# A change to a kernel

A Trainium2 kernel in raw Bass. Each change is traced through the code before it is run; then its result is given, and at the end why.

## The inputs

The reference program's inputs, by name, type and shape:

~~~text
x: float32 [64, 128, 128]
adj: float32 [128, 128]
L0_gnn_Wg0: float32 [128, 128]
L0_gnn_bg0: float32 [128]
L0_gnn_Wg1: float32 [128, 128]
L0_gnn_bg1: float32 [128]
L0_gnn_Wih: float32 [4, 512, 128]
L0_gnn_Whh: float32 [4, 512, 128]
L0_gnn_bih: float32 [4, 512]
L0_gnn_bhh: float32 [4, 512]
L1_gnn_W: float32 [128, 128]
L1_gnn_a: float32 [256, 1]
L2_gnn_Wqkv: float32 [128, 384]
L2_gnn_Wo: float32 [128, 128]
L3_gnn_W1: float32 [128, 128]
L3_gnn_b1: float32 [128]
L3_gnn_W2: float32 [128, 128]
L3_gnn_b2: float32 [128]
~~~

## The kernel

This version passes the check below. Parts that the changes do not touch are left out, as marked.

~~~python
from contextlib import ExitStack
import numpy as np
import concourse.bass as bass
from concourse import mybir
F32 = mybir.dt.float32
BF16 = mybir.dt.bfloat16
U32 = mybir.dt.uint32
ALU = mybir.AluOpType
ACT = mybir.ActivationFunctionType
AX = mybir.AxisListType
P = 128
B = 64
D = 128
GB = 4
NG = B // GB
W4 = GB * D
SKIPS = 4
ALPHA = 0.2
NEG = -1e30
EPS = 1e-5
BATCH = {1: 4, 2: 8, 3: 8, 4: 16}
STEPS = P - 2
POINTS = (32, 64, 64)
KB = 16
NB = P // 2 // KB
PACE = (5, 4, 4)
TWIST_PACE = 6
def ds(a, n):
    return slice(a, a + n)
def v4(t, s, f):
    return t[:, 0:s * 2 * f].rearrange("p (s c f) -> p s c f", s=s, c=2)
class Chain:
    def __init__(self, eng, sem, base=0):
        self.eng, self.sem, self.n = eng, sem, base
    def note(self, ins):
        self.n += 1
        ins.then_inc(self.sem, 1)
        return self.n
    def __call__(self, ins):
        self.eng.wait_ge(self.sem, self.note(ins))
STATS_AT = 0
PRE_AT = 6
FINISH_AT = 8
GRAPH_AT = 10
LSTM_AT = GRAPH_AT + 2 * NG + 1
def gates(s):
    return (0, 2, 1, 3) if s else (0, 2, 3)
class Unit:
    def __init__(self, p, it, s, h):
        self.p, self.it, self.s, self.h = p, it, s, h
        self.gb, self.nw = BATCH[p], P // p
        self.n = self.gb * self.nw
        self.b0 = (2 * it + h) * self.gb
# ... lines 54 to 80 left out
UNITS = timetable()
GATES_AT, PRODUCT_AT, FINISH_UNIT_AT = {}, {}, {}
# ... lines 83 to 87 left out
FIRST_MIXER_STEPS = max(STEPS, UNITS[-1].finish_at + 1)
N_GATES = UNITS[-1].k0 + len(gates(UNITS[-1].s))
HALVES = 2 * (NG + 1)
GAT_H, ATT_H = 0, HALVES + 2
N_HALVES = ATT_H + HALVES + 1
SLOTS = [("gat", k) for k in range(-1, NG + 1)] + [("root", 3)] + [("att", k) for k in range(-1, NG + 1)] + [("root", 4)]
def needs(slot):
    kind, k = slot
    if kind == "root":
        return (ATT_H if k == 3 else N_HALVES + 1) - 1
    h0 = GAT_H if kind == "gat" else ATT_H
    return h0 + (2 * k + 2 if k < NG else 2 * NG - 1)
def block_ends():
    ends, h = [], 0
    for ps in range(len(POINTS)):
        for b in range(NB):
            h += sum(1 for s in range(b * KB, (b + 1) * KB) if s % PACE[ps] == PACE[ps] - 1)
            ends.append(h)
        h += 2
    return ends
def slot_of_block(n):
    reach = block_ends()[n] + (0 if n % NB == NB - 1 else 2)
    return max(j for j in range(len(SLOTS)) if needs(SLOTS[j]) <= reach)
HIST_AFTER = max(j for j in range(len(SLOTS)) if needs(SLOTS[j]) <= block_ends()[NB - 1] + 2)
BLOCKS_AFTER = {}
for _n in range(len(POINTS) * NB):
    BLOCKS_AFTER.setdefault(slot_of_block(_n), []).append(_n)
def build(nc, A_, out_d):
    with ExitStack() as ctx:
        sb = lambda n, s, d=F32: ctx.enter_context(nc.sbuf_tensor(n, s, d))
        sem = lambda n: ctx.enter_context(nc.semaphore(n))
        sems = lambda names: [sem(n) for n in names.split()]
        bank = [ctx.enter_context(nc.psum_tensor(f"bank{i}", [P, 512], F32)) for i in range(8)]
        ident, low, upper, sub, ones, iota_f, limit_row = [sb(n, [P, P]) for n in "ident low upper sub ones iota_f limit_row".split()]
        identb = sb("identb", [P, P], BF16)
        half, grid, limit = sb("half", [P, 1]), sb("grid", [P, POINTS[0]]), sb("limit", [P, 1])
        adj, A, A1, Ln = [sb(n, [P, P]) for n in "adj A A1 Ln".split()]
        X3 = [sb(f"X3{i}", [P, 3]) for i in range(2)]
        sa, g2 = sb("sa", [P, 3]), sb("g2", [P, 2])
        V, GAM = sb("V", [P, P]), sb("GAM", [P, P])
        col = {n: sb("col_" + n, [P, 1]) for n in (
            "deg rowsum diag pos inv dinv root p nb den rec wn sg2 c u sgm mxe mxd mnd lo w cnt1 lam mn idx ss inr lmax sign gcol").split()}
        Nm, NT, XT, VT, D_, QT, TT_ = [sb(n, [P, P]) for n in "Nm NT XT VT D_ QT TT_".split()]
        W01, de, ne2p, eneg = sb("W01", [P, 2 * P]), sb("de", [P, 2 * P]), sb("ne2p", [P, P + 1]), sb("eneg", [P, P + 1])
        d2, n2 = sb("d2", [P, P // 2, 2]), sb("n2", [P, P // 2, 2])
# ... lines 133 to 138 left out
        en8, pc, qc, esg = sb("en8", [P, 8]), sb("pc", [P, 7]), sb("qc", [P, 7]), sb("esg", [P, 7])
        X, HT = sb("X", [P, B, D]), sb("HT", [P, B, P])
        adjT, wg0, wg1, w1T, w1, wo, l3w1, l3w2 = [sb(n, [P, P]) for n in "adjT wg0 wg1 w1T w1 wo l3w1 l3w2".split()]
        brow, rs4, bg4 = sb("brow", [1, 3, P]), sb("rs4", [1, GB, P]), sb("bg4", [1, GB, P])
        wih, whh = sb("wih", [P, SKIPS, 4, P]), sb("whh", [P, SKIPS, 4, P])
        bl, bias = sb("bl", [P, 2, SKIPS * 4]), sb("bias", [P, SKIPS * 4])
        avec, wa = sb("avec", [P, 2]), sb("wa", [P, 2])
# ... lines 146 to 150 left out
        T = [[sb(f"T{i}{k}", [P, W4]) for k in range(6)] for i in range(2)]
        sm = [sb(f"sm{i}", [P, 16]) for i in range(2)]
        G = [sb(f"G{i}", [P, 4, 512]) for i in range(2)]
        C = [sb(f"C{i}", [P, 512]) for i in range(2)]
        H = [sb(f"H{i}", [P, 512]) for i in range(2)]
        HTf = HT[:, :, :].rearrange("p b t -> p (b t)")
        DL = [g[:, :, :].rearrange("p a b -> p (a b)") for g in G]
        PB = [HTf[:, ds(2304 * i, 2304)] for i in range(2)]
        prod = HTf[:, ds(4608, 2048)]
        c_adj, x_in, w_in = sems("c_adj x_in w_in")
        out_done = [sem("out_done0"), sem("out_done1")]
        s_pool, s_const, identb_ready = sems("s_pool s_const identb_ready")
        deg_ps, dinv_in, dinv_rt, dinv_rep, ln_r, ln_t = sems("deg_ps dinv_in dinv_rt dinv_rep ln_r ln_t")
        x_ready, oh_ready, s_ready, gx_ready, sa_ready, root_ready, v_ready, vr_ready, p_ready, kk_ready, gam_ready, w_ready, wr_ready = sems(
            "x_ready oh_ready s_ready gx_ready sa_ready root_ready v_ready vr_ready p_ready kk_ready gam_ready w_ready wr_ready")
        td_in, td_rep, wy_ps, wy_sb, wy_v = sems("td_in td_rep wy_ps wy_sb wy_v")
        m_ready, dl_ready, p_done, pr_ready, sgn_ready, sum_ps, hist_in, hist_ps = sems(
            "m_ready dl_ready p_done pr_ready sgn_ready sum_ps hist_in hist_ps")
        lam_rdy, lam_ps, nrm_in, nrm_rt, z_rdy, z_ps, y_rdy, u_ps, u_sb = sems("lam_rdy lam_ps nrm_in nrm_rt z_rdy z_ps y_rdy u_ps u_sb")
        ch_e, ch_r, ch_n = sems("ch_e ch_r ch_n")
        stats_in, rstd_rt, ln_rdy, pre_pe, pre_sb = sems("stats_in rstd_rt ln_rdy pre_pe pre_sb")
        a_h, a_s0, a_u1, a_s1, a_h1, a_s2, a_u2, a_s3, a_out = [sem("a_" + n) for n in "h s0 u1 s1 h1 s2 u2 s3 out".split()]
        l_pe, l_act, l_ig, l_c, l_t, l_h = [sem("l_" + n) for n in "pe act ig c t h".split()]
        st_T, st_x = sem("st_T"), sem("st_x")
        g_h, g_T, g_hT, g_w, g_wh, g_m, g_e, g_PT, g_pT, g_o, g_x = [sem("g_" + n) for n in "h T hT w wh m e PT pT o x".split()]
        q_h, q_T, q_hT, q_g, q_gT, q_s, q_v, q_vs, q_m, q_e, q_PT, q_pT, q_o, q_x = [sem("q_" + n) for n in "h T hT g gT s v vs m e PT pT o x".split()]
        r_h, r_s0, r_a, r_s1, r_hid, r_s2, r_o2, r_s3, r_out = [sem("r_" + n) for n in "h s0 a s1 hid s2 o2 s3 out".split()]
        blk = ctx.enter_context(nc.Block())
        def half4(t):
            return t[:, :].rearrange("p (b d) -> p b d", b=GB)
        def gate_bank(k):
            return bank[2 + k % 6]
        @blk.sync
        def _(e):
            e.dma_start(adj[:, :], A_["adj"]).then_inc(c_adj, 16)
            for k in range(4):
                e.dma_start(X[:, ds(16 * k, 16), :], A_["x"][ds(16 * k, 16)].rearrange("b t d -> t b d")).then_inc(x_in, 16)
            for g in range(NG):
                e.wait_ge(r_out, g + 1)
                e.dma_start(out_d[ds(g * GB, GB)].rearrange("b t d -> t b d"), half4(T[g % 2][5])).then_inc(out_done[g % 2], 16)
            for s in out_done:
                e.wait_ge(s, 16 * NG // 2)
        @blk.gpsimd
        def _(e):
            e.memset(ones[:, :], 1.0).then_inc(s_pool, 1)
            e.memset(half[:, :], 0.5).then_inc(s_pool, 1)
            e.memset(V[:, STEPS:P], 0.0).then_inc(s_pool, 1)
            e.memset(GAM[:, STEPS:P], 0.0).then_inc(s_pool, 1)
            e.iota(iota_f[:, :], pattern=[[1, P]], base=0, channel_multiplier=0, allow_small_or_imprecise_dtypes=True).then_inc(s_pool, 1)
            e.iota(limit[:, :], pattern=[[0, 1]], base=-P, channel_multiplier=2, allow_small_or_imprecise_dtypes=True).then_inc(s_pool, 1)
            e.iota(limit_row[:, :], pattern=[[2, P]], base=-P, channel_multiplier=0, allow_small_or_imprecise_dtypes=True).then_inc(s_pool, 1)
            e.iota(grid[:, :], pattern=[[1, POINTS[0]]], base=0, channel_multiplier=POINTS[0], allow_small_or_imprecise_dtypes=True).then_inc(s_pool, 1)
            e.wait_ge(s_pool, 8)
            for t, op, base, cm, st in ((ident, ALU.is_equal, 0, 1, -1), (low, ALU.is_gt, 0, 1, -1), (upper, ALU.is_gt, 0, -1, 1), (sub, ALU.is_equal, -1, 1, -1)):
                e.affine_select(out=t[:, :], in_=ones[:, :], compare_op=op, fill=0.0, base=base, pattern=[[st, P]], channel_multiplier=cm).then_inc(s_const, 1)
            e.wait_ge(s_const, 4)
            e.tensor_copy(out=identb[:, :], in_=ident[:, :]).then_inc(identb_ready, 1)
            e.tensor_copy(out=X3[0][:, 1:2], in_=ident[:, 1:2]).then_inc(oh_ready, 1)
            e.wait_ge(dinv_in, 1)
            e.tensor_tensor(out=col["root"][:, :], in0=col["inv"][:, :], in1=half[:, :], op=ALU.pow).then_inc(dinv_rt, 1)
            e.wait_ge(dinv_rep, 1)
            for i in range(FIRST_MIXER_STEPS):
                if i < STEPS:
                    e.wait_ge(sa_ready, i + 1)
                    e.tensor_tensor(out=col["root"][:, :], in0=sa[:, 0:1], in1=half[:, :], op=ALU.pow).then_inc(root_ready, 1)
                if i < STEPS - 1:
                    e.wait_ge(gx_ready, i)
                    e.wait_ge(p_ready, i)
                    e.tensor_copy(out=X3[(i + 1) % 2][:, 1:2], in_=ident[:, ds(i + 2, 1)]).then_inc(oh_ready, 1)
                for x in PRODUCT_AT.get(i, []):
                    u, h, n = x.index, x.h, x.n
                    e.wait_ge(l_act, x.k0 + 2)
                    if u >= 2:
                        e.wait_ge(l_h, u - 1)
                    o = T[h][2] if x.s else C[h]
                    e.tensor_tensor(out=o[:, 0:n], in0=G[h][:, 0, 0:n], in1=G[h][:, 2, 0:n], op=ALU.mult).then_inc(l_ig, 1)
            for ps, f in enumerate(POINTS):
                def table(b):
                    n = ps * NB + b
                    if b == 0:
                        e.wait_ge(m_ready, ps + 1)
                    if n >= 2:
                        e.wait_ge(p_done, n - 1)
                    e.tensor_tensor(out=v4(DL[n % 2], KB, f), in0=M[:, 0:f].unsqueeze(1).unsqueeze(1).to_broadcast([P, KB, 2, f]),
                                    in1=d2[:, ds(b * KB, KB), :].unsqueeze(3).to_broadcast([P, KB, 2, f]), op=ALU.subtract).then_inc(dl_ready, 1)
                table(0)
                for b in range(NB):
                    if b < NB - 1:
                        table(b + 1)
                    n = ps * NB + b
                    e.wait_ge(p_done, n + 1)
                    if n:
                        e.wait_ge(sgn_ready, n)
                    pb = v4(PB[n % 2], KB + 2, f)
                    pr = v4(prod, KB, f)
                    if b < NB - 1:
                        e.tensor_tensor(out=pr, in0=pb[:, 1:KB + 1], in1=pb[:, 2:KB + 2], op=ALU.mult).then_inc(pr_ready, 1)
                    else:
                        e.tensor_tensor(out=pr[:, 0:KB - 1], in0=pb[:, 1:KB], in1=pb[:, 2:KB + 1], op=ALU.mult).then_inc(pr_ready, 1)
                        e.tensor_tensor(out=pr[:, KB - 1, 0], in0=pb[:, KB, 0], in1=pb[:, KB + 1, 0], op=ALU.mult).then_inc(pr_ready, 1)
            e.wait_ge(nrm_in, 1)
            e.tensor_tensor(out=col["root"][:, :], in0=col["inr"][:, :], in1=half[:, :], op=ALU.pow).then_inc(nrm_rt, 1)
        @blk.scalar
        def _(e):
# ... lines 255 to 266 left out
            def ln(g, done):
                for b in range(g * GB, (g + 1) * GB):
                    i = e.activation(T[g % 2][0][:, ds(b % GB * D, D)], X[:, b, :], ACT.Relu, bias=nbias[:, b:b + 1], scale=rstd[:, b:b + 1])
                i.then_inc(done, 1)
            def copy(dst, src, done):
                e.copy(out=dst[:, :], in_=src[:, :]).then_inc(done, 1)
            def root(n):
                e.wait_ge(stats_in, n)
                e.activation(rootv[:, :], var[:, :], ACT.Sqrt).then_inc(rstd_rt, 1)
            for i in range(FIRST_MIXER_STEPS):
# ... lines 277 to 281 left out
                if 0 <= g < NG and not odd:
                    e.wait_ge(a_s0, g + 1)
                    copy(T[g % 2][1], bank[2], a_u1)
                elif 0 <= g < NG:
                    if g + 1 < NG:
                        ln(g + 1, a_h)
                    e.wait_ge(a_s2, g + 1)
                    copy(T[g % 2][3], bank[4], a_u2)
                if i in FINISH_UNIT_AT:
# ... lines 291 to 337 left out
            for it in range(NG // 2):
# ... lines 339 to 344 left out
                for g in pair:
                    e.wait_ge(r_s1, g + 1)
                    e.activation(T[g % 2][2][:, :], bank[4 * (g % 2) + 1][:, :], ACT.Relu, bias=l3b1[:, 0:1]).then_inc(r_hid, 1)
        @blk.tensor
        def _(e):
            bc = lambda v: v.to_broadcast([P, P])
            mm = lambda out, l, r, start=True, stop=True: e.matmul(out, l, r, start=start, stop=stop)
            def each(dst, lhs, rhs, start=True):
                for b in range(GB):
                    i = mm(dst[:, ds(b * P, P)], lhs(b), rhs(b), start=start, stop=start or b == GB - 1)
                return i
            def turn(dst, src):
                for b in range(GB):
                    i = e.transpose(dst[:, ds(b * P, P)], src[:, ds(b * P, P)], ident[:, :])
                return i
            part = lambda t: (lambda b: t[:, ds(b * P, P)])
            whole = lambda t: (lambda b: t[:, :])
            e.wait_ge(c_adj, 16)
            e.wait_ge(s_const, 4)
            mm(bank[0][:, 0:1], adj[:, :], ones[:, 0:1]).then_inc(deg_ps, 1)
            e.wait_ge(dinv_rep, 1)
            mm(bank[1][:, 0:P], bc(col["dinv"][:, 0:1]), ident[:, :]).then_inc(dinv_rep, 1)
            e.wait_ge(ln_r, 1)
            e.transpose(bank[0][:, 0:P], Ln[:, :], ident[:, :]).then_inc(ln_t, 1)
            def one_off():
                e.wait_ge(w_in, 16 * 18)
                mm(bank[2][0:1, 0:P], ones[:, 0:1], adjT[:, :]).then_inc(pre_pe, 1)
                mm(bank[3][:, 0:2], w1T[:, :], avec[:, :]).then_inc(pre_pe, 1)
                mm(bank[4][:, 0:P], qkvT[:, 0, :], qkvT[:, 1, :]).then_inc(pre_pe, 1)
                mm(bank[5][:, 0:P], qkvT[:, 2, :], wo[:, :]).then_inc(pre_pe, 1)
                mm(bank[6][:, 0:P], ones[0:1, :], b2r[0:1, :]).then_inc(pre_pe, 1)
            def window(w):
                i, place = divmod(w, 3)
                g, odd = divmod(i - GRAPH_AT, 2)
                if i == PRE_AT and place == 0:
                    one_off()
                if 0 <= g < NG and not odd and place == 0:
                    if g == 0:
                        e.wait_ge(pre_sb, 7)
                    e.wait_ge(a_h, g + 1)
                    each(bank[2], part(T[g % 2][0]), whole(adjT)).then_inc(a_s0, 1)
                if 0 <= g - 1 < NG and not odd and place == 1:
                    g = g - 1
                    e.wait_ge(a_u2, g + 1)
                    e.wait_ge(a_out, g)
                    mm(bank[5][:, :], brow[0:1, 1, :], rs4[0:1, :, :], stop=False)
                    mm(bank[5][:, :], wg1[:, :], T[g % 2][3][:, :], start=False).then_inc(a_s3, 1)
                    g = g + 1
                if 0 <= g < NG and not odd and place == 2:
                    e.wait_ge(a_u1, g + 1)
                    mm(bank[3][:, :], brow[0:1, 2, :], bg4[0:1, :, :], stop=False)
                    each(bank[3], part(T[g % 2][1]), whole(wg0), start=False).then_inc(a_s1, 1)
                if 0 <= g < NG and odd and place == 1:
                    e.wait_ge(a_h1, g + 1)
                    each(bank[4], part(T[g % 2][2]), whole(adjT)).then_inc(a_s2, 1)
                for x, q in GATES_AT.get(w, []):
                    gate, k, n, h = gates(x.s)[q], x.k0 + q, x.n, x.h
                    if k == 0:
                        e.wait_ge(a_out, NG)
                    if q == 0 and x.needs is not None:
                        e.wait_ge(l_h, x.needs + 1)
                    if q == 0 and x.s:
                        e.wait_ge(l_h, x.index - 1)
                    if k >= 6:
                        e.wait_ge(l_act, k - 5)
                    o = gate_bank(k)[:, 0:n]
                    xs = HT[:, ds(x.b0, x.gb), x.s:x.s + (x.nw - 1) * x.p + 1:x.p]
                    i = mm(o.rearrange("p (b w) -> p b w", b=x.gb), wih[:, x.p - 1, gate, :], xs, stop=(x.s == 0))
                    if x.s:
                        i = mm(o, whh[:, x.p - 1, gate, :], H[h][:, 0:n], start=False)
                    i.then_inc(l_pe, 1)
            for i in range(FIRST_MIXER_STEPS):
                if i < STEPS:
                    xi = X3[i % 2]
                    e.wait_ge(x_ready, 2 * i + 2)
                    e.wait_ge(oh_ready, i + 1)
                    mm(bank[0][:, 0:3], bc(xi[:, 0:1]), xi[:, 0:3]).then_inc(s_ready, 1)
                    mm(bank[1][:, 0:2], A[:, :], xi[:, 0:2]).then_inc(gx_ready, 1)
                window(3 * i)
                if i < STEPS:
                    v = V[:, i:i + 1]
                    e.wait_ge(v_ready, i + 1)
                    mm(bank[0][:, ds(P, P)], bc(v), ident[:, :]).then_inc(vr_ready, 1)
                    e.wait_ge(p_ready, i + 1)
                    mm(bank[0][:, 4:5], bc(v), col["p"][:, :]).then_inc(kk_ready, 1)
                window(3 * i + 1)
                if i < STEPS:
                    e.wait_ge(w_ready, i + 1)
                    mm(bank[1][:, ds(P, P)], bc(col["wn"][:, 0:1]), ident[:, :]).then_inc(wr_ready, 1)
                window(3 * i + 2)
            e.wait_ge(l_h, len(UNITS))
            e.wait_ge(td_in, 2)
            mm(bank[3][:, 0:2 * P], ones[:, :], W01[:, :]).then_inc(td_rep, 1)
            mm(bank[0][:, 0:P], V[:, :], V[:, :]).then_inc(wy_ps, 1)
            e.transpose(bank[1][:, 0:P], V[:, :], ident[:, :]).then_inc(wy_ps, 1)
            def residual_turns(k):
                for g in range(3 * k, min(3 * k + 3, NG)):
                    if g >= 4:
                        e.wait_ge(st_x, g - 3)
                    for b in range(GB):
                        t = e.transpose(bank[4 + g % 4][:, ds(b * P, P)], HT[:, g * GB + b, :], ident[:, :])
                    t.then_inc(st_T, 1)
# ... lines 447 to 530 left out
        def _(e):
            c = lambda n: col[n][:, :]
            TT = lambda o, a, b, op: e.tensor_tensor(out=o, in0=a, in1=b, op=op)
            STT = lambda o, a, s, b, o0, o1: e.scalar_tensor_tensor(out=o, in0=a, scalar=s, in1=b, op0=o0, op1=o1)
            TS = lambda o, a, s1, s2, o0, o1=None: e.tensor_scalar(o, a, s1, s2, o0, *([o1] if o1 else []))
            link = Chain(e, ch_e)
            net = Chain(e, ch_n)
            def rows(b):
                return e.bn_stats(out=stat[:, b, :], in_=X[:, b, :])
            def stats_1():
                net(TT(mean[:, :], stat[:, :, 1], stat[:, :, 4], ALU.add))
                net(TT(dm[:, :], stat[:, :, 1], stat[:, :, 4], ALU.subtract))
                net(TT(var[:, :], stat[:, :, 2], stat[:, :, 5], ALU.add))
                net(TS(var[:, :], var[:, :], 1.0 / D, EPS, ALU.mult, ALU.add))
                net(TT(dm[:, :], dm[:, :], dm[:, :], ALU.mult))
                net(STT(var[:, :], dm[:, :], 0.25, var[:, :], ALU.mult, ALU.add))
                e.reciprocal(out=var[:, :], in_=var[:, :]).then_inc(stats_in, 1)
            def stats_2(n):
                e.wait_ge(rstd_rt, n)
                net(e.reciprocal(out=dm[:, :], in_=rootv[:, :]))
                net(TT(dm[:, :], dm[:, :], var[:, :], ALU.mult))
                net(TT(dm[:, :], dm[:, :], rootv[:, :], ALU.add))
                net(TS(rstd[:, :], dm[:, :], 0.5, None, ALU.mult))
                STT(nbias[:, :], mean[:, :], -0.5, rstd[:, :], ALU.mult, ALU.mult).then_inc(ln_rdy, 1)
            def one_off():
                net(TS(gmask[:, :], adj[:, :], 0.0, NEG, ALU.is_equal, ALU.mult))
                net(TS(cmask[:, :], upper[:, :], NEG, None, ALU.mult))
                net(TT(sq[:, :], ones[:, :], upper[:, :], ALU.subtract))
                net(TT(sq[:, :], sq[:, :], adj[:, :], ALU.mult))
                net(TT(cmask[:, :], cmask[:, :], sq[:, :], ALU.add))
                e.wait_ge(w_in, 16 * 18)
                net(TT(bias[:, :], bl[:, 0, :], bl[:, 1, :], ALU.add))
                e.wait_ge(pre_pe, 5)
                e.tensor_copy(out=brow[0:1, 2, :], in_=bank[2][0:1, 0:P]).then_inc(pre_sb, 1)
                e.tensor_copy(out=wa[:, :], in_=bank[3][:, 0:2]).then_inc(pre_sb, 1)
                e.tensor_copy(out=mqk[:, :], in_=bank[4][:, 0:P]).then_inc(pre_sb, 1)
                e.tensor_copy(out=wvo[:, :], in_=bank[5][:, 0:P]).then_inc(pre_sb, 1)
                e.tensor_copy(out=b2rep[:, :], in_=bank[6][:, 0:P]).then_inc(pre_sb, 1)
                e.wait_ge(pre_sb, 5)
                e.tensor_copy(out=rs4[:, :, :], in_=brow[0:1, 2:3, :].to_broadcast([1, GB, P])).then_inc(pre_sb, 1)
                e.tensor_copy(out=bg4[:, :, :], in_=brow[0:1, 0:1, :].to_broadcast([1, GB, P])).then_inc(pre_sb, 1)
            def first_mixer(i, place):
                g, odd = divmod(i - GRAPH_AT, 2)
                j = i - STATS_AT
                if place == 0 and 0 <= j < 8:
                    e.wait_ge(x_in, 64)
                    for b in range(8 * j, 8 * j + 8):
                        r = rows(b)
                    net(r)
                if place == 0 and i == PRE_AT + 1:
                    one_off()
                if place == 0 and i == FINISH_AT:
                    stats_1()
                if place == 2 and i == FINISH_AT:
                    stats_2(1)
                if place == 0 and odd and 0 <= g < NG:
                    e.wait_ge(a_s1, g + 1)
                    TS(T[g % 2][2][:, :], bank[3][:, :], 0.0, None, ALU.max).then_inc(a_h1, 1)
                if place == 2 and not odd and 0 <= g - 1 < NG:
                    e.wait_ge(a_s3, g)
                    TS(HT[:, ds((g - 1) * GB, GB), :].rearrange("p b d -> p (b d)"), bank[5][:, :], 0.0, None, ALU.max).then_inc(a_out, 1)
                if i in FINISH_UNIT_AT:
                    x = FINISH_UNIT_AT[i]
                    u, h, n = x.index, x.h, x.n
                    if place == 0 and x.s:
                        e.wait_ge(l_act, x.k0 + 3)
                        net(TT(C[h][:, 0:n], G[h][:, 1, 0:n], C[h][:, 0:n], ALU.mult))
                    if place == 1 and x.s:
                        e.wait_ge(l_ig, u + 1)
                        TT(C[h][:, 0:n], C[h][:, 0:n], T[h][2][:, 0:n], ALU.add).then_inc(l_c, 1)
                    if place == 2:
                        e.wait_ge(l_t, u + 1)
                        v3 = lambda a: a.rearrange("p (b w) -> p b w", b=x.gb)
                        o = v3(H[h][:, 0:n]) if x.s < x.p - 1 else HT[:, ds(x.b0, x.gb), x.p - 1:x.p - 1 + (x.nw - 1) * x.p + 1:x.p]
                        TT(o, v3(G[h][:, 3, 0:n]), v3(T[h][3][:, 0:n]), ALU.mult).then_inc(l_h, 1)
            def residual(g):
                e.wait_ge(st_T, g + 1)
                xg = X[:, ds(g * GB, GB), :]
                TT(xg, half4(bank[4 + g % 4]), xg, ALU.add).then_inc(st_x, 1)
                e.wait_ge(st_x, g + 1)
                for b in range(g * GB, (g + 1) * GB):
                    r = rows(b)
                net(r)
# ... lines 614 to 626 left out
            def gat_scores(g):
                t, bk, m = T[g % 2], bank[3 * (g % 2):], sm[g % 2]
                e.wait_ge(g_w, g + 1)
                net(e.tensor_copy(out=m[:, 0:GB], in_=bk[0][:, 0:GB]))
                for b in range(GB):
                    i = STT(t[3][:, ds(b * P, P)], bk[2][:, ds(b * P, P)], m[:, b:b + 1], gmask[:, :], ALU.add, ALU.add)
                net(i)
                net(STT(t[3][:, :], t[3][:, :], ALPHA, t[3][:, :], ALU.mult, ALU.max))
                e.tensor_reduce(out=m[:, 4:8], in_=half4(t[3]), axis=AX.X, op=ALU.max, negate=True).then_inc(g_m, 1)
            def att_scores(g):
                t, bk, m = T[g % 2], bank[3 * (g % 2):], sm[g % 2]
                e.wait_ge(q_v, g + 1)
                e.tensor_copy(out=H[g % 2][:, :], in_=bk[0][:, :]).then_inc(q_vs, 1)
                e.wait_ge(q_s, g + 1)
                net(STT(half4(t[3]), half4(bk[2]), float(D) ** -0.5, cmask[:, :].unsqueeze(1).to_broadcast([P, GB, P]), ALU.mult, ALU.add))
                e.tensor_reduce(out=m[:, 4:8], in_=half4(t[3]), axis=AX.X, op=ALU.max, negate=True).then_inc(q_m, 1)
# ... lines 643 to 666 left out
            link(e.tensor_tensor_reduce(out=A1[:, :], in0=adj[:, :], in1=ident[:, :], scale=1.0, scalar=0.0, op0=ALU.mult, op1=ALU.add, accum_out=c("diag")))
# ... lines 668 to 671 left out
            link(TS(c("inv"), c("deg"), 1e-30, None, ALU.max))
            e.reciprocal(out=c("inv"), in_=c("inv")).then_inc(dinv_in, 1)
            e.wait_ge(dinv_rt, 1)
            TT(c("dinv"), c("root"), c("pos"), ALU.mult).then_inc(dinv_rep, 1)
            e.wait_ge(dinv_rep, 2)
            link(STT(A1[:, :], ident[:, :], c("deg"), adj[:, :], ALU.mult, ALU.subtract))
            STT(Ln[:, :], A1[:, :], c("dinv"), bank[1][:, 0:P], ALU.mult, ALU.mult).then_inc(ln_r, 1)
            e.wait_ge(ln_t, 1)
            e.wait_ge(ln_r, 1)
            link(TT(A1[:, :], bank[0][:, 0:P], Ln[:, :], ALU.add))
            link(TS(A[:, :], A1[:, :], 0.5, None, ALU.mult))
            for i in range(FIRST_MIXER_STEPS):
                hh = i < STEPS
                if hh:
                    xi, v, gam = X3[i % 2], V[:, i:i + 1], GAM[:, i:i + 1]
                    TT(xi[:, 0:1], A[:, i:i + 1], low[:, i:i + 1], ALU.mult).then_inc(x_ready, 1)
                    TT(xi[:, 2:3], A[:, i:i + 1], low[:, i + 1:i + 2], ALU.mult).then_inc(x_ready, 1)
                first_mixer(i, 0)
                if hh:
                    e.wait_ge(s_ready, i + 1)
                    e.tensor_copy(out=sa[:, :], in_=bank[0][:, 0:3]).then_inc(sa_ready, 1)
                    e.wait_ge(sa_ready, i + 1)
                    link(TS(c("sg2"), sa[:, 1:2], 0.0, 2.0, ALU.is_ge, ALU.mult))
                    e.wait_ge(gx_ready, i + 1)
                    link(e.tensor_copy(out=g2[:, :], in_=bank[1][:, 0:2]))
                first_mixer(i, 1)
                if hh:
                    e.wait_ge(root_ready, i + 1)
                    link(STT(c("nb"), c("sg2"), 1.0, c("root"), ALU.subtract, ALU.mult))
                    STT(v, xi[:, 1:2], c("nb"), xi[:, 0:1], ALU.mult, ALU.add).then_inc(v_ready, 1)
                    STT(c("p"), g2[:, 1:2], c("nb"), g2[:, 0:1], ALU.mult, ALU.add).then_inc(p_ready, 1)
                    link(STT(c("den"), sa[:, 1:2], c("nb"), sa[:, 0:1], ALU.mult, ALU.add))
                    link(TS(c("den"), c("den"), 1e-30, None, ALU.max))
                    link(e.reciprocal(out=c("rec"), in_=c("den")))
                    STT(gam, sa[:, 2:3], 0.0, c("rec"), ALU.is_gt, ALU.mult).then_inc(gam_ready, 1)
                    e.wait_ge(kk_ready, i + 1)
                    e.wait_ge(gam_ready, i + 1)
                    link(TS(c("c"), bank[0][:, 4:5], gam, -0.5, ALU.mult, ALU.mult))
                    link(STT(c("u"), v, c("c"), c("p"), ALU.mult, ALU.add))
                    TS(c("wn"), c("u"), gam, -1.0, ALU.mult, ALU.mult).then_inc(w_ready, 1)
                    e.wait_ge(w_ready, i + 1)
                    e.wait_ge(vr_ready, i + 1)
                    link(STT(A1[:, :], bank[0][:, ds(P, P)], c("wn"), A[:, :], ALU.mult, ALU.add))
                first_mixer(i, 2)
                if hh:
                    e.wait_ge(wr_ready, i + 1)
                    link(STT(A[:, :], bank[1][:, ds(P, P)], v, A1[:, :], ALU.mult, ALU.add))
            TT(W01[:, 0:P], A[:, :], ident[:, :], ALU.mult).then_inc(td_in, 1)
            TT(W01[:, P:2 * P], A[:, :], sub[:, :], ALU.mult).then_inc(td_in, 1)
            e.wait_ge(td_rep, 1)
# ... lines 722 to 754 left out
            link(e.tensor_reduce(out=c("mxe"), in_=ee, axis=AX.X, op=ALU.max, apply_absolute_value=True))
            link(e.tensor_reduce(out=c("mxd"), in_=d, axis=AX.X, op=ALU.max))
            link(e.tensor_reduce(out=c("mnd"), in_=d, axis=AX.X, op=ALU.min))
# ... lines 758 to 761 left out
            link(e.tensor_scalar(c("sgm").bitcast(U32), c("w").bitcast(U32), 0x7f800000, 0x7f000000, ALU.bitwise_and, ALU.bitwise_xor))
# ... lines 763 to 828 left out
                    link(e.tensor_copy(out=c("cnt1"), in_=bank[6][:, 0:1]))
                else:
                    link(TS(red[:, 0:f], cnt[:, 0:f], limit[:, :], None, ALU.is_le))
                    link(e.tensor_reduce(out=c("cnt1"), in_=red[:, 0:f], axis=AX.X, op=ALU.add))
# ... lines 833 to 858 left out
            link(e.tensor_reduce(out=c("mn"), in_=gq[:, :], axis=AX.X, op=ALU.min))
            link(TS(msk[:, :], gq[:, :], c("mn"), None, ALU.is_le))
            link(STT(msk[:, :], msk[:, :], -1000.0, iota_f[:, :], ALU.mult, ALU.add))
            link(e.tensor_reduce(out=c("idx"), in_=msk[:, :], axis=AX.X, op=ALU.min))
# ... lines 863 to 870 left out
            link(e.tensor_tensor_reduce(out=sq[:, :], in0=zb[:, :], in1=zb[:, :], scale=1.0, scalar=0.0, op0=ALU.mult, op1=ALU.add, accum_out=c("ss")))
# ... lines 872 to 878 left out
            link(e.tensor_reduce(out=c("lmax"), in_=bank[6][:, 0:P], axis=AX.X, op=ALU.max, apply_absolute_value=True))
# ... lines 880 to 923 left out
def kernel(x, adj, L0_gnn_Wg0, L0_gnn_bg0, L0_gnn_Wg1, L0_gnn_bg1, L0_gnn_Wih, L0_gnn_Whh, L0_gnn_bih, L0_gnn_bhh,
# ... lines 925 to 939 left out
    A_ = {n: nc.dram_tensor(f"in_{n}", a.shape, F32, kind="ExternalInput").ap() for n, a in arrays.items()}
    out_d = nc.dram_tensor("out_x", (B, P, D), F32, kind="ExternalOutput").ap()
# ... lines 942 to 945 left out
~~~

## The check

Each version is built for the chip and then run in the instruction-level simulator with its race detector on. The run must end, and the outputs must be finite and agree with the reference within bounds. A version can fail by a data race, a semaphore race, a deadlock, NaN or inf, wrong values, a read of memory that it has not written, or a refusal by the build. The simulator fills memory that was never written with NaN and refuses most reads of bytes that still belong to an earlier tile. The race detector takes semaphore waits and drains, with what follows from them, as order. Queue order serves between TensorE's matmuls and transposes, except in the row-tile case below; on another engine it does not order a compute instruction's write after an earlier compute instruction's read, whatever the distance. It also counts as data races, when nothing orders them, two engines on one PSUM bank and 32-partition quadrant, reads included; two matmuls from different row tiles of one tiling mode into one bank and quadrant; and two Pool instructions in which different Q7 cores both read or both write the same 16 partitions, the cores being counted from each operand's start partition. A wait on an engine's compute instruction covers its earlier compute instructions. Most reads of SBUF or PSUM bytes last written under another tensor's name are refused, padding included.

## Change 1, to the kernel above

~~~diff
--- before.py
+++ after.py
@@ -123,10 +123,11 @@
         half, grid, limit = sb("half", [P, 1]), sb("grid", [P, POINTS[0]]), sb("limit", [P, 1])
         adj, A, A1, Ln = [sb(n, [P, P]) for n in "adj A A1 Ln".split()]
         X3 = [sb(f"X3{i}", [P, 3]) for i in range(2)]
+        vm, xm, xc = sb("vm", [P, 2]), sb("xm", [P, 2]), sb("xc", [P, 1])
         sa, g2 = sb("sa", [P, 3]), sb("g2", [P, 2])
         V, GAM = sb("V", [P, P]), sb("GAM", [P, P])
         col = {n: sb("col_" + n, [P, 1]) for n in (
-            "deg rowsum diag pos inv dinv root p nb den rec wn sg2 c u sgm mxe mxd mnd lo w cnt1 lam mn idx ss inr lmax sign gcol").split()}
+            "deg rowsum diag pos inv dinv root p nb den rec wn sg2 s0 c gv gp sgm mxe mxd mnd lo w cnt1 lam mn idx ss inr lmax sign gcol").split()}
         Nm, NT, XT, VT, D_, QT, TT_ = [sb(n, [P, P]) for n in "Nm NT XT VT D_ QT TT_".split()]
         W01, de, ne2p, eneg = sb("W01", [P, 2 * P]), sb("de", [P, 2 * P]), sb("ne2p", [P, P + 1]), sb("eneg", [P, P + 1])
         d2, n2 = sb("d2", [P, P // 2, 2]), sb("n2", [P, P // 2, 2])
@@ -139,7 +140,7 @@
         en8, pc, qc, esg = sb("en8", [P, 8]), sb("pc", [P, 7]), sb("qc", [P, 7]), sb("esg", [P, 7])
         X, HT = sb("X", [P, B, D]), sb("HT", [P, B, P])
         adjT, wg0, wg1, w1T, w1, wo, l3w1, l3w2 = [sb(n, [P, P]) for n in "adjT wg0 wg1 w1T w1 wo l3w1 l3w2".split()]
-        brow, rs4, bg4 = sb("brow", [1, 3, P]), sb("rs4", [1, GB, P]), sb("bg4", [1, GB, P])
+        brow, bias0, bias1 = sb("brow", [1, 3, P]), sb("bias0", [P, P]), sb("bias1", [P, P])
         wih, whh = sb("wih", [P, SKIPS, 4, P]), sb("whh", [P, SKIPS, 4, P])
         bl, bias = sb("bl", [P, 2, SKIPS * 4]), sb("bias", [P, SKIPS * 4])
         avec, wa = sb("avec", [P, 2]), sb("wa", [P, 2])
@@ -161,15 +162,15 @@
         out_done = [sem("out_done0"), sem("out_done1")]
         s_pool, s_const, identb_ready = sems("s_pool s_const identb_ready")
         deg_ps, dinv_in, dinv_rt, dinv_rep, ln_r, ln_t = sems("deg_ps dinv_in dinv_rt dinv_rep ln_r ln_t")
-        x_ready, oh_ready, s_ready, gx_ready, sa_ready, root_ready, v_ready, vr_ready, p_ready, kk_ready, gam_ready, w_ready, wr_ready = sems(
-            "x_ready oh_ready s_ready gx_ready sa_ready root_ready v_ready vr_ready p_ready kk_ready gam_ready w_ready wr_ready")
+        x_ready, a_ready, oh_ready, s_ready, gx_ready, sa_ready, root_ready, v_ready, vr_ready, p_ready, kk_ready, gam_ready, w_ready, wr_ready = sems(
+            "x_ready a_ready oh_ready s_ready gx_ready sa_ready root_ready v_ready vr_ready p_ready kk_ready gam_ready w_ready wr_ready")
         td_in, td_rep, wy_ps, wy_sb, wy_v = sems("td_in td_rep wy_ps wy_sb wy_v")
         m_ready, dl_ready, p_done, pr_ready, sgn_ready, sum_ps, hist_in, hist_ps = sems(
             "m_ready dl_ready p_done pr_ready sgn_ready sum_ps hist_in hist_ps")
         lam_rdy, lam_ps, nrm_in, nrm_rt, z_rdy, z_ps, y_rdy, u_ps, u_sb = sems("lam_rdy lam_ps nrm_in nrm_rt z_rdy z_ps y_rdy u_ps u_sb")
         ch_e, ch_r, ch_n = sems("ch_e ch_r ch_n")
         stats_in, rstd_rt, ln_rdy, pre_pe, pre_sb = sems("stats_in rstd_rt ln_rdy pre_pe pre_sb")
-        a_h, a_s0, a_u1, a_s1, a_h1, a_s2, a_u2, a_s3, a_out = [sem("a_" + n) for n in "h s0 u1 s1 h1 s2 u2 s3 out".split()]
+        a_h, a_s0, a_u1, a_s1, a_b0, a_h1, a_s2, a_u2, a_s3, a_b1, a_out = [sem("a_" + n) for n in "h s0 u1 s1 b0 h1 s2 u2 s3 b1 out".split()]
         l_pe, l_act, l_ig, l_c, l_t, l_h = [sem("l_" + n) for n in "pe act ig c t h".split()]
         st_T, st_x = sem("st_T"), sem("st_x")
         g_h, g_T, g_hT, g_w, g_wh, g_m, g_e, g_PT, g_pT, g_o, g_x = [sem("g_" + n) for n in "h T hT w wh m e PT pT o x".split()]
@@ -205,7 +206,7 @@
                 e.affine_select(out=t[:, :], in_=ones[:, :], compare_op=op, fill=0.0, base=base, pattern=[[st, P]], channel_multiplier=cm).then_inc(s_const, 1)
             e.wait_ge(s_const, 4)
             e.tensor_copy(out=identb[:, :], in_=ident[:, :]).then_inc(identb_ready, 1)
-            e.tensor_copy(out=X3[0][:, 1:2], in_=ident[:, 1:2]).then_inc(oh_ready, 1)
+            e.tensor_copy(out=X3[0][:, 2:3], in_=ident[:, 1:2]).then_inc(oh_ready, 1)
             e.wait_ge(dinv_in, 1)
             e.tensor_tensor(out=col["root"][:, :], in0=col["inv"][:, :], in1=half[:, :], op=ALU.pow).then_inc(dinv_rt, 1)
             e.wait_ge(dinv_rep, 1)
@@ -216,7 +217,7 @@
                 if i < STEPS - 1:
                     e.wait_ge(gx_ready, i)
                     e.wait_ge(p_ready, i)
-                    e.tensor_copy(out=X3[(i + 1) % 2][:, 1:2], in_=ident[:, ds(i + 2, 1)]).then_inc(oh_ready, 1)
+                    e.tensor_copy(out=X3[(i + 1) % 2][:, 2:3], in_=ident[:, ds(i + 2, 1)]).then_inc(oh_ready, 1)
                 for x in PRODUCT_AT.get(i, []):
                     u, h, n = x.index, x.h, x.n
                     e.wait_ge(l_act, x.k0 + 2)
@@ -282,7 +283,12 @@
                 if 0 <= g < NG and not odd:
                     e.wait_ge(a_s0, g + 1)
                     copy(T[g % 2][1], bank[2], a_u1)
-                elif 0 <= g < NG:
+                if 1 <= g <= NG and not odd:
+                    e.wait_ge(a_b1, g)
+                    e.activation(HT[:, ds((g - 1) * GB, GB), :].rearrange("p b d -> p (b d)"), T[(g - 1) % 2][4][:, :], ACT.Relu).then_inc(a_out, 1)
+                if 0 <= g < NG and odd:
+                    e.wait_ge(a_b0, g + 1)
+                    e.activation(T[g % 2][2][:, :], T[g % 2][5][:, :], ACT.Relu).then_inc(a_h1, 1)
                     if g + 1 < NG:
                         ln(g + 1, a_h)
                     e.wait_ge(a_s2, g + 1)
@@ -349,9 +355,9 @@
         def _(e):
             bc = lambda v: v.to_broadcast([P, P])
             mm = lambda out, l, r, start=True, stop=True: e.matmul(out, l, r, start=start, stop=stop)
-            def each(dst, lhs, rhs, start=True):
+            def each(dst, lhs, rhs):
                 for b in range(GB):
-                    i = mm(dst[:, ds(b * P, P)], lhs(b), rhs(b), start=start, stop=start or b == GB - 1)
+                    i = mm(dst[:, ds(b * P, P)], lhs(b), rhs(b))
                 return i
             def turn(dst, src):
                 for b in range(GB):
@@ -373,30 +379,30 @@
                 mm(bank[4][:, 0:P], qkvT[:, 0, :], qkvT[:, 1, :]).then_inc(pre_pe, 1)
                 mm(bank[5][:, 0:P], qkvT[:, 2, :], wo[:, :]).then_inc(pre_pe, 1)
                 mm(bank[6][:, 0:P], ones[0:1, :], b2r[0:1, :]).then_inc(pre_pe, 1)
+                e.wait_ge(pre_sb, 5)
+                mm(bank[3][:, ds(P, P)], brow[0:1, 2, :], brow[0:1, 0, :]).then_inc(pre_pe, 1)
+                mm(bank[4][:, ds(P, P)], brow[0:1, 1, :], brow[0:1, 2, :]).then_inc(pre_pe, 1)
             def window(w):
                 i, place = divmod(w, 3)
                 g, odd = divmod(i - GRAPH_AT, 2)
                 if i == PRE_AT and place == 0:
                     one_off()
-                if 0 <= g < NG and not odd and place == 0:
+                if not 0 <= g < NG:
+                    pass
+                elif not odd and place == 0:
                     if g == 0:
                         e.wait_ge(pre_sb, 7)
                     e.wait_ge(a_h, g + 1)
                     each(bank[2], part(T[g % 2][0]), whole(adjT)).then_inc(a_s0, 1)
-                if 0 <= g - 1 < NG and not odd and place == 1:
-                    g = g - 1
-                    e.wait_ge(a_u2, g + 1)
-                    e.wait_ge(a_out, g)
-                    mm(bank[5][:, :], brow[0:1, 1, :], rs4[0:1, :, :], stop=False)
-                    mm(bank[5][:, :], wg1[:, :], T[g % 2][3][:, :], start=False).then_inc(a_s3, 1)
-                    g = g + 1
-                if 0 <= g < NG and not odd and place == 2:
+                elif not odd and place == 2:
                     e.wait_ge(a_u1, g + 1)
-                    mm(bank[3][:, :], brow[0:1, 2, :], bg4[0:1, :, :], stop=False)
-                    each(bank[3], part(T[g % 2][1]), whole(wg0), start=False).then_inc(a_s1, 1)
-                if 0 <= g < NG and odd and place == 1:
+                    each(bank[3], part(T[g % 2][1]), whole(wg0)).then_inc(a_s1, 1)
+                elif odd and place == 1:
                     e.wait_ge(a_h1, g + 1)
                     each(bank[4], part(T[g % 2][2]), whole(adjT)).then_inc(a_s2, 1)
+                elif odd and place == 2:
+                    e.wait_ge(a_u2, g + 1)
+                    mm(bank[5][:, :], wg1[:, :], T[g % 2][3][:, :]).then_inc(a_s3, 1)
                 for x, q in GATES_AT.get(w, []):
                     gate, k, n, h = gates(x.s)[q], x.k0 + q, x.n, x.h
                     if k == 0:
@@ -416,17 +422,18 @@
             for i in range(FIRST_MIXER_STEPS):
                 if i < STEPS:
                     xi = X3[i % 2]
-                    e.wait_ge(x_ready, 2 * i + 2)
+                    e.wait_ge(x_ready, i + 1)
                     e.wait_ge(oh_ready, i + 1)
                     mm(bank[0][:, 0:3], bc(xi[:, 0:1]), xi[:, 0:3]).then_inc(s_ready, 1)
-                    mm(bank[1][:, 0:2], A[:, :], xi[:, 0:2]).then_inc(gx_ready, 1)
+                    e.wait_ge(a_ready, i + 1)
+                    mm(bank[1][:, 0:2], A[:, :], xi[:, 0:3:2]).then_inc(gx_ready, 1)
                 window(3 * i)
                 if i < STEPS:
                     v = V[:, i:i + 1]
                     e.wait_ge(v_ready, i + 1)
-                    mm(bank[0][:, ds(P, P)], bc(v), ident[:, :]).then_inc(vr_ready, 1)
                     e.wait_ge(p_ready, i + 1)
                     mm(bank[0][:, 4:5], bc(v), col["p"][:, :]).then_inc(kk_ready, 1)
+                    mm(bank[0][:, ds(P, P)], bc(v), ident[:, :]).then_inc(vr_ready, 1)
                 window(3 * i + 1)
                 if i < STEPS:
                     e.wait_ge(w_ready, i + 1)
@@ -566,15 +573,15 @@
                 e.tensor_copy(out=mqk[:, :], in_=bank[4][:, 0:P]).then_inc(pre_sb, 1)
                 e.tensor_copy(out=wvo[:, :], in_=bank[5][:, 0:P]).then_inc(pre_sb, 1)
                 e.tensor_copy(out=b2rep[:, :], in_=bank[6][:, 0:P]).then_inc(pre_sb, 1)
-                e.wait_ge(pre_sb, 5)
-                e.tensor_copy(out=rs4[:, :, :], in_=brow[0:1, 2:3, :].to_broadcast([1, GB, P])).then_inc(pre_sb, 1)
-                e.tensor_copy(out=bg4[:, :, :], in_=brow[0:1, 0:1, :].to_broadcast([1, GB, P])).then_inc(pre_sb, 1)
+                e.wait_ge(pre_pe, 7)
+                e.tensor_copy(out=bias0[:, :], in_=bank[3][:, ds(P, P)]).then_inc(pre_sb, 1)
+                e.tensor_copy(out=bias1[:, :], in_=bank[4][:, ds(P, P)]).then_inc(pre_sb, 1)
             def first_mixer(i, place):
                 g, odd = divmod(i - GRAPH_AT, 2)
                 j = i - STATS_AT
-                if place == 0 and 0 <= j < 8:
-                    e.wait_ge(x_in, 64)
-                    for b in range(8 * j, 8 * j + 8):
+                if 0 <= j < 8:
+                    e.wait_ge(x_in, 16 * (j // 2 + 1))
+                    for b in range(8 * j + (0, 4, 6)[place], 8 * j + (4, 6, 8)[place]):
                         r = rows(b)
                     net(r)
                 if place == 0 and i == PRE_AT + 1:
@@ -585,10 +592,10 @@
                     stats_2(1)
                 if place == 0 and odd and 0 <= g < NG:
                     e.wait_ge(a_s1, g + 1)
-                    TS(T[g % 2][2][:, :], bank[3][:, :], 0.0, None, ALU.max).then_inc(a_h1, 1)
-                if place == 2 and not odd and 0 <= g - 1 < NG:
+                    TT(half4(T[g % 2][5]), half4(bank[3]), bias0[:, :].unsqueeze(1).to_broadcast([P, GB, P]), ALU.add).then_inc(a_b0, 1)
+                if place == 0 and not odd and 0 <= g - 1 < NG:
                     e.wait_ge(a_s3, g)
-                    TS(HT[:, ds((g - 1) * GB, GB), :].rearrange("p b d -> p (b d)"), bank[5][:, :], 0.0, None, ALU.max).then_inc(a_out, 1)
+                    TT(half4(T[(g - 1) % 2][4]), half4(bank[5]), bias1[:, :].unsqueeze(1).to_broadcast([P, GB, P]), ALU.add).then_inc(a_b1, 1)
                 if i in FINISH_UNIT_AT:
                     x = FINISH_UNIT_AT[i]
                     u, h, n = x.index, x.h, x.n
@@ -680,42 +687,52 @@
             e.wait_ge(ln_r, 1)
             link(TT(A1[:, :], bank[0][:, 0:P], Ln[:, :], ALU.add))
             link(TS(A[:, :], A1[:, :], 0.5, None, ALU.mult))
+            TT(X3[0][:, 0:2], A[:, 0:1].to_broadcast([P, 2]), low[:, 0:2], ALU.mult).then_inc(x_ready, 1)
+            e.tensor_copy(out=c("s0"), in_=half[:, :]).then_inc(a_ready, 1)
             for i in range(FIRST_MIXER_STEPS):
                 hh = i < STEPS
+                first_mixer(i, 0)
                 if hh:
                     xi, v, gam = X3[i % 2], V[:, i:i + 1], GAM[:, i:i + 1]
-                    TT(xi[:, 0:1], A[:, i:i + 1], low[:, i:i + 1], ALU.mult).then_inc(x_ready, 1)
-                    TT(xi[:, 2:3], A[:, i:i + 1], low[:, i + 1:i + 2], ALU.mult).then_inc(x_ready, 1)
-                first_mixer(i, 0)
-                if hh:
                     e.wait_ge(s_ready, i + 1)
                     e.tensor_copy(out=sa[:, :], in_=bank[0][:, 0:3]).then_inc(sa_ready, 1)
                     e.wait_ge(sa_ready, i + 1)
-                    link(TS(c("sg2"), sa[:, 1:2], 0.0, 2.0, ALU.is_ge, ALU.mult))
+                    link.note(TS(c("sg2"), sa[:, 2:3], 0.0, 2.0, ALU.is_ge, ALU.mult))
+                    link(TS(c("s0"), sa[:, 0:1], 1e-30, None, ALU.max))
                     e.wait_ge(gx_ready, i + 1)
                     link(e.tensor_copy(out=g2[:, :], in_=bank[1][:, 0:2]))
                 first_mixer(i, 1)
                 if hh:
                     e.wait_ge(root_ready, i + 1)
                     link(STT(c("nb"), c("sg2"), 1.0, c("root"), ALU.subtract, ALU.mult))
-                    STT(v, xi[:, 1:2], c("nb"), xi[:, 0:1], ALU.mult, ALU.add).then_inc(v_ready, 1)
+                    STT(v, xi[:, 2:3], c("nb"), xi[:, 0:1], ALU.mult, ALU.add).then_inc(v_ready, 1)
                     STT(c("p"), g2[:, 1:2], c("nb"), g2[:, 0:1], ALU.mult, ALU.add).then_inc(p_ready, 1)
-                    link(STT(c("den"), sa[:, 1:2], c("nb"), sa[:, 0:1], ALU.mult, ALU.add))
-                    link(TS(c("den"), c("den"), 1e-30, None, ALU.max))
+                    link(STT(c("den"), sa[:, 2:3], c("nb"), c("s0"), ALU.mult, ALU.add))
                     link(e.reciprocal(out=c("rec"), in_=c("den")))
-                    STT(gam, sa[:, 2:3], 0.0, c("rec"), ALU.is_gt, ALU.mult).then_inc(gam_ready, 1)
+                    STT(gam, sa[:, 1:2], 0.0, c("rec"), ALU.is_gt, ALU.mult).then_inc(gam_ready, 1)
+                    e.wait_ge(gam_ready, i + 1)
+                    link.note(TS(c("gv"), v, gam, -1.0, ALU.mult, ALU.mult))
+                    link.note(TS(c("gp"), c("p"), gam, -1.0, ALU.mult, ALU.mult))
                     e.wait_ge(kk_ready, i + 1)
-                    e.wait_ge(gam_ready, i + 1)
                     link(TS(c("c"), bank[0][:, 4:5], gam, -0.5, ALU.mult, ALU.mult))
-                    link(STT(c("u"), v, c("c"), c("p"), ALU.mult, ALU.add))
-                    TS(c("wn"), c("u"), gam, -1.0, ALU.mult, ALU.mult).then_inc(w_ready, 1)
+                    STT(c("wn"), c("gv"), c("c"), c("gp"), ALU.mult, ALU.add).then_inc(w_ready, 1)
+                    k = link.note(TT(vm[:, :], v.to_broadcast([P, 2]), low[:, i + 1:i + 3] if i < P - 3 else low[:, i + 1:i + 2].to_broadcast([P, 2]), ALU.mult))
                     e.wait_ge(w_ready, i + 1)
                     e.wait_ge(vr_ready, i + 1)
-                    link(STT(A1[:, :], bank[0][:, ds(P, P)], c("wn"), A[:, :], ALU.mult, ALU.add))
+                    k = link.note(STT(xc[:, :], bank[0][:, P + i + 1:P + i + 2], c("wn"), A[:, i + 1:i + 2], ALU.mult, ALU.add))
+                    ka = link.note(STT(A1[:, :], bank[0][:, ds(P, P)], c("wn"), A[:, :], ALU.mult, ALU.add))
+                    if i < STEPS - 1:
+                        e.wait_ge(ch_e, k)
+                        link(TT(xm[:, :], xc[:, :].to_broadcast([P, 2]), low[:, i + 1:i + 3], ALU.mult))
                 first_mixer(i, 2)
                 if hh:
                     e.wait_ge(wr_ready, i + 1)
-                    link(STT(A[:, :], bank[1][:, ds(P, P)], v, A1[:, :], ALU.mult, ALU.add))
+                    if i < STEPS - 1:
+                        STT(X3[(i + 1) % 2][:, 0:2], vm[:, :], bank[1][:, P + i + 1:P + i + 2], xm[:, :], ALU.mult, ALU.add).then_inc(x_ready, 1)
+                    else:
+                        e.wait_ge(ch_e, ka)
+                    STT(A[:, :], bank[1][:, ds(P, P)], v, A1[:, :], ALU.mult, ALU.add).then_inc(a_ready, 1)
+                    e.wait_ge(a_ready, i + 2)
             TT(W01[:, 0:P], A[:, :], ident[:, :], ALU.mult).then_inc(td_in, 1)
             TT(W01[:, P:2 * P], A[:, :], sub[:, :], ALU.mult).then_inc(td_in, 1)
             e.wait_ge(td_rep, 1)
~~~

### Trace

1. The diff in order, without judgement.
- New tiles `vm`, `xm`, `xc`. `den` stays, `u` goes, and `s0`, `gv`, `gp` arrive.
- `rs4` and `bg4` become `bias0` and `bias1`.
- New semaphores `a_ready`, `a_b0`, `a_b1`.
- Pool: the one-hot moves to column 2 of `X3`.
- Scalar: Relu into `HT` (`a_out`) and into `T[..][2]` (`a_h1`).
- Tensor: `each` loses `start`. `one_off` gains a `pre_sb` wait and two matmuls into banks 3 and 4. `window` moves the bank 5 product to odd place 2. `x_ready` counts one per step, `a_ready` is waited for before `gx`, and `kk` now comes before `vr` in bank 0.
- Vector: the bias copies wait for `pre_pe` 7. Stats are split over three places. Bias adds replace the max operations. The reflection loop is reordered.

2. Column meanings. Step 0 has `X3[0][:, 0:2]` = `A[:, 0:1]` times `low[:, 0:2]`, and column 2 is `ident[:, 1:2]`. Bank 0 columns 0:3 then hold x·x, the tail sum, and the x element at row 1. `sg2` and `den` read `sa[:, 2:3]` and `gam` reads `sa[:, 1:2]`, which agrees. `xi[:, 0:3:2]` picks columns 0 and 2, so `g2` keeps its meaning.

3. Algebra. wn was -(v·c + p)·gam; now `gv`·c + `gp` gives the same. The next x is v·wn[i+1] + (v[i+1]·wn + A[:, i+1]), masked by `low[:, i+1:i+3]`. For i=124 the mask is columns 125 and 126. For i=125 the else branch uses column 126 alone, and `X3` is not written. `den` is at least `s0`, since the sign of `nb` follows the element at `sa[:, 2:3]`. Values agree.

4. Does the vector engine reuse small tiles too early? `e.wait_ge(a_ready, i + 2)` ends each step and covers reads of `vm`, `xm` and `A1`. `link(TT(xm...))` waits beyond `ka`, so `A1` is complete before `A` is written; the last trip waits for `ka` explicitly. `X3[(i+1)%2]` was last read in step i-1, whose PE reads were covered by `gx_ready` and whose vector reads were covered by `link(...den...)`. Pool's one-hot write waits for `gx_ready` i and `p_ready` i. Each reuse has a wait.

5. Bank 1 across steps. `gx` of step i+1 waits for `a_ready` i+2, raised by the `A` write that reads bank 1. Bank 0 across steps: the `s_ready` matmul waits for `x_ready` i+2, which comes after `link(TT(xm...))` has covered the reads of bank 0. Both of those hand-overs hold.

6. Bank 0 inside one step. At step 0 PE waits for `v_ready` 1 and `p_ready` 1, then issues `mm(bank[0][:, 4:5], ...).then_inc(kk_ready, 1)` and directly after it `mm(bank[0][:, ds(P, P)], bc(v), ident[:, :]).then_inc(vr_ready, 1)`. Can vector read bank 0 while the second still writes?
Vector does `e.wait_ge(kk_ready, i + 1)` and then `TS(c("c"), bank[0][:, 4:5], ...)`. Its wait `e.wait_ge(vr_ready, i + 1)` comes only later, after `wn` has been issued. The waits between `first_mixer(i, 1)` and the read are `root_ready`, its own chain, `gam_ready` (its own), and `kk_ready`. None covers `vr`. Earlier the order was `vr` then `kk`, so `kk_ready` covered both matmuls.
The columns are disjoint (4 against 128:256), yet both operands span all 128 partitions of one 2 KiB bank. The Trainium skill's PSUM page says two engines on the same bank and quadrant collide even on disjoint columns, and asks for a guard by bank and quadrant. The check counts this as a data race, reads included. The write and the read are unordered in step 0 and in each step after it that is reached.

7. `one_off` on PE. `window(18)` (i=6, place 0) issues five matmuls and then does `e.wait_ge(pre_sb, 5)`. Who raises it? The printed increments are vector's copies in its own `one_off`, called in `first_mixer(7, 0)` by `i == PRE_AT + 1`. Vector must first finish step 6, including `e.wait_ge(kk_ready, 7)`. PE issues the seventh `kk` matmul only after `window(18)` returns. PE holds `kk_ready` at 6 and waits for `pre_sb`; vector waits for `kk_ready` 7 with `pre_sb` at 0. This is a cycle among the printed lines. The old total of 7 for `pre_sb` was exactly vector's 5 plus 2, so no unseen increment fits the passing count. The run would stop at step 6 if it gets there.

8. Stats split. At j=0 `x_in` is waited for at 16. Four DMAs share one semaphore on the same queue. The Trainium skill's DMA page says DMA completion is not FIFO per issuing engine and that engine completions of later DMAs can fill the count. So `e.wait_ge(x_in, 16)` can be met by different increments, where 64 was unambiguous. This is a real semaphore hazard too. It is first met in `first_mixer(0, 0)`, ahead of the `kk` read of the same step. Whether the detector splits completions by DMA decides how it is reported; later waits 32 and 48 have the same form. The `X` bytes themselves might also be read before they land.

9. Weighing step 8 further. All four loads start right at the beginning on sync, after the `adj` load. Vector reaches step 0 only after the degree, root and Laplacian chain. The loads can be done by then, though nothing printed proves it, and the semaphore order stays unproven.

10. Graph part, in brief. At odd i vector adds from bank 3 into `T[g%2][5]` (`a_b0`), and scalar makes `T[g%2][2]`. PE waits for `a_h1` before bank 4. Bank 5 is written at odd place 2 after `a_u2`, and read at the next even place 0 after `a_s3`. The next write of bank 5 waits for `a_u2` g+2, behind scalar's `a_b1` wait. `bias0` and `bias1` are full 128-partition tiles written before `pre_sb` reaches 7. K=1 operands `brow[0:1, ...]` share partition 0. No further fault appears.

11. Ranking. Three faults stand. The bank 0 overlap of `vr` with the read into `c` is unordered in step 0 and is stated outright in the check. The cycle over `pre_sb` and `kk_ready` is certain but lies six steps later. The shared `x_in` waits depend on how DMA completions are modelled. The forecast is a data race on PSUM bank 0 at step 0, with the deadlock at step 6 as the main alternative if races are reported only after the run ends.

Verdict before the run: it fails with a data race (chance of passing: 2 in 100).

### Result

The version failed with a semaphore race.

~~~text
SemaphoreRace: DVE (I-6306) waits for semaphore $101 x_in >= 16, which can be met by SP (I-53) (incremented it to 16) and also by SP (I-56) (incremented it to 64): on hardware the wait may pass after either.
~~~

## Trying a fix

Step 8 found this fault. DVE I-6306 is the first `e.wait_ge(x_in, 16 * (j // 2 + 1))`, asking for 16 on $101; SP I-53 and I-56 are the first and fourth X loads, reaching 16 and 64. A repair can order each load's increment behind the previous ones. Steps 6 and 7 name two further faults, mended too.

~~~diff
--- before.py
+++ after.py
@@ -186,4 +186,6 @@
             e.dma_start(adj[:, :], A_["adj"]).then_inc(c_adj, 16)
             for k in range(4):
+                if k:
+                    e.wait_ge(x_in, 16 * k)
                 e.dma_start(X[:, ds(16 * k, 16), :], A_["x"][ds(16 * k, 16)].rearrange("b t d -> t b d")).then_inc(x_in, 16)
             for g in range(NG):
@@ -380,4 +382,5 @@
                 mm(bank[5][:, 0:P], qkvT[:, 2, :], wo[:, :]).then_inc(pre_pe, 1)
                 mm(bank[6][:, 0:P], ones[0:1, :], b2r[0:1, :]).then_inc(pre_pe, 1)
+            def bias_products():
                 e.wait_ge(pre_sb, 5)
                 mm(bank[3][:, ds(P, P)], brow[0:1, 2, :], brow[0:1, 0, :]).then_inc(pre_pe, 1)
@@ -386,4 +389,6 @@
                 i, place = divmod(w, 3)
                 g, odd = divmod(i - GRAPH_AT, 2)
+                if i == PRE_AT + 1 and place == 0:
+                    bias_products()
                 if i == PRE_AT and place == 0:
                     one_off()
@@ -433,5 +438,5 @@
                     e.wait_ge(v_ready, i + 1)
                     e.wait_ge(p_ready, i + 1)
-                    mm(bank[0][:, 4:5], bc(v), col["p"][:, :]).then_inc(kk_ready, 1)
+                    mm(bank[1][:, 4:5], bc(v), col["p"][:, :]).then_inc(kk_ready, 1)
                     mm(bank[0][:, ds(P, P)], bc(v), ident[:, :]).then_inc(vr_ready, 1)
                 window(3 * i + 1)
@@ -715,5 +720,5 @@
                     link.note(TS(c("gp"), c("p"), gam, -1.0, ALU.mult, ALU.mult))
                     e.wait_ge(kk_ready, i + 1)
-                    link(TS(c("c"), bank[0][:, 4:5], gam, -0.5, ALU.mult, ALU.mult))
+                    link(TS(c("c"), bank[1][:, 4:5], gam, -0.5, ALU.mult, ALU.mult))
                     STT(c("wn"), c("gv"), c("c"), c("gp"), ALU.mult, ALU.add).then_inc(w_ready, 1)
                     k = link.note(TT(vm[:, :], v.to_broadcast([P, 2]), low[:, i + 1:i + 3] if i < P - 3 else low[:, i + 1:i + 2].to_broadcast([P, 2]), ALU.mult))
~~~

Each X load is now issued after the earlier count is full, so every `x_in` wait has one meaning and the total stays 64. The `kk` product moves to bank 1, whose `g2` read precedes `p_ready` and whose `wr` write follows `w_ready`. The bias products move to step 7, where vector can raise `pre_sb` to 5 without step 7's reflection. Left-out scalar lines and the new `HT` writer remain the main risk. Chance of passing: 84 in 100.

The patched version passed the check.

The pass confirms that ordering the loads removes the message; the patched version was not run on a chip. The patch cures the fault but adds more order than needed: sync now holds each load of `X` until the previous one has landed, giving up their overlap, where a semaphore per load would keep it. No run tested the bank 1 and `bias_products` hunks alone.

## Why change 1 failed

The deciding rule is in the message: a wait that different increments can meet is a semaphore race. With equal increments, such as these loads' 16 each, one that the wait did not count is safe only when it is ordered after the wait or after the counted increments. In the passing kernel `e.wait_ge(x_in, 64)` asked for the total, so every load had to finish.

A chip can be harmed too. The Trainium skill's DMA page says that increments of several DMAs in flight can fill a shared count before the earlier data has landed, and reports stale reads on trn2. No run shows whether these loads would still be in flight at the first wait.

The trace in hindsight. Step 8 reached the cause, and even placed it "ahead of the `kk` read of the same step". Step 11 went wrong: it ranked the bank 0 conflict first and made the semaphore fault depend on "how DMA completions are modelled". The check fails a wait that different increments can meet, and `e.wait_ge(x_in, 16 * (j // 2 + 1))` in `first_mixer(0, 0)` precedes `e.wait_ge(kk_ready, i + 1)`.

The other two faults, of steps 6 and 7, follow from the printed lines, but no run showed either. The patched version has neither: the `kk` product goes to `bank[1][:, 4:5]`, away from the `vr` write, and the tensor engine waits for `pre_sb` 5 at step 7, where vector's copies need nothing more from it.

To carry over. When a wait for the total of several DMAs on one semaphore is cut into partial thresholds, check that only the intended loads can supply each count. Where a wait asks for less than the total of DMAs in flight together, they need a semaphore each or an order between them. Here the run named the earlier ambiguous wait and not the later bank conflict.
